# A change to a kernel

A Trainium2 kernel in Tile. Each change is traced through the code before it is run; then its result is given, and at the end why.

## The kernel

This version passes the check below.

~~~python
from contextlib import ExitStack
import concourse.bass as bass
import concourse.tile as tile
from concourse import mybir
from concourse._compat import with_exitstack
from concourse.masks import make_identity
F32 = mybir.dt.float32
BF16 = mybir.dt.bfloat16
I32 = mybir.dt.int32
AF = mybir.ActivationFunctionType
OP = mybir.AluOpType
AX = mybir.AxisListType
PE = mybir.EngineType.PE
P = 128
N = 3125
D = 128
E = 53125
NB = (N + P - 1) // P
NP = NB * P
TAIL = N - (NB - 1) * P
BANK = 512
BPB = BANK // P
NCH = (NB + BPB - 1) // BPB
EP = 125
EC = E // EP
NT = (E + NB * (P - 1)) // P
NT = (NT + 7) // 8 * 8
REC = 4
GRP = 8
RB = 2 * BANK
EPS = 1e-5
@with_exitstack
def gnn_kernel(ctx: ExitStack, tc: tile.TileContext, a: dict, out: bass.AP):
    nc = tc.nc
    R8 = a["L1_gnn_W"].shape[0]
    R16, NBASE = a["L2_gnn_comp"].shape
    NL = a["L0_gnn_W1"].shape[0]
    DE = a["edge_attr_32"].shape[1]
    const = ctx.enter_context(tc.tile_pool(name="const", bufs=1))
    dram = ctx.enter_context(tc.tile_pool(name="dram", bufs=1, space=bass.MemoryType.DRAM))
    psum = ctx.enter_context(tc.tile_pool(name="psum", bufs=1, space=bass.MemoryType.PSUM))
    PS = psum.tile([P, NCH, BANK], F32, name="PS")
    acc = PS.rearrange("p k c -> p (k c)")
    aux = psum.tile([P, BANK], F32, name="aux")
    slots = dram.tile([P * NT, REC], F32, name="slots")
    xtab = [dram.tile([NP, D], F32, name=f"xtab{l}") for l in range(NL)]
    t8 = dram.tile([NP * R8, D], F32, name="t8")
    t16 = dram.tile([NP * R16, D], F32, name="t16")
    g8 = dram.tile([NP * R8, D], F32, name="g8")
    ident = const.tile([P, P], F32, name="ident")
    make_identity(nc, ident)
    iota_row = const.tile([P, P], F32, name="iota_row")
    nc.gpsimd.iota(iota_row, pattern=[[1, P]], base=0, channel_multiplier=0,
                   allow_small_or_imprecise_dtypes=True)
    iota_p = const.tile([P, 1], F32, name="iota_p")
    nc.gpsimd.iota(iota_p, pattern=[[0, 1]], base=0, channel_multiplier=1,
                   allow_small_or_imprecise_dtypes=True)
    zeros = const.tile([P, BANK], F32, name="zeros")
    nc.vector.memset(zeros, 0.0)
    ones = const.tile([P, P], F32, name="ones")
    nc.vector.memset(ones, 1.0)
    eps = const.tile([P, 1], F32, name="eps")
    nc.vector.memset(eps, EPS)
    x_sb = const.tile([P, NB, D], F32, name="x_sb")
    xT = const.tile([P, NP], F32, name="xT")
    dl = const.tile([P, NT], F32, name="dl")
    srcI = const.tile([P, NT], I32, name="srcI")
    t8I = const.tile([P, NT], I32, name="t8I")
    t16I = const.tile([P, NT], I32, name="t16I")
    w_e = const.tile([P, NT], F32, name="w_e")
    r8 = const.tile([P, NT, R8], F32, name="r8")
    cinv = const.tile([P, NB * R8], F32, name="cinv")
    deg = const.tile([P, NB], F32, name="deg")
    boff = const.tile([1, 2, NT], I32, name="boff")
    def load(name, shape, src):
        t = const.tile(shape, src.dtype, name=name)
        nc.scalar.dma_start(t, src)
        return t
    def row(ap, n):
        return bass.AP(tensor=ap.tensor, offset=ap.offset, ap=[[0, P], [1, n]])
    with tc.tile_pool(name="bins", bufs=1) as bp:
        raw = {}
        for n_, eng in (("dst", nc.sync), ("src", nc.scalar), ("edge_type_8", nc.sync), ("edge_type_16", nc.scalar)):
            raw[n_] = bp.tile([EP, EC], I32, name=f"raw_{n_}")
            eng.dma_start(raw[n_], a[n_].rearrange("(p c) -> p c", p=EP))
        empty = bp.tile([P, NT, REC], F32, name="empty")
        nc.gpsimd.memset(empty, 0.0)
        nc.gpsimd.memset(empty[:, :, 1:2], -1.0)
        lanes = slots.rearrange("(p t) w -> p t w", p=P)
        nc.sync.dma_start(lanes, empty)
        nc.vector.memset(x_sb[:, NB - 1, :], 0.0)
        nc.sync.dma_start(x_sb[:, :NB - 1, :], a["x"][:(NB - 1) * P, :].rearrange("(b p) d -> p b d", p=P))
        nc.sync.dma_start(x_sb[:TAIL, NB - 1, :], a["x"][(NB - 1) * P:, :])
        meta = bp.tile([EP, EC, REC], F32, name="meta")
        blkI = bp.tile([EP, EC], I32, name="blkI")
        nc.vector.tensor_scalar(blkI, raw["dst"], 7, None, op0=OP.arith_shift_right)
        blk = bp.tile([EP, EC], F32, name="blk")
        nc.vector.tensor_copy(blk, blkI)
        dstf = bp.tile([EP, EC], F32, name="dstf")
        nc.vector.tensor_copy(dstf, raw["dst"])
        nc.vector.tensor_copy(meta[:, :, 0], raw["src"])
        nc.vector.scalar_tensor_tensor(meta[:, :, 1], blk, -float(P), dstf, op0=OP.mult, op1=OP.add)
        nc.vector.tensor_copy(meta[:, :, 2], raw["edge_type_8"])
        nc.vector.tensor_copy(meta[:, :, 3], raw["edge_type_16"])
        inb = bp.tile([EP, NB, EC], BF16, name="inb")
        nc.vector.tensor_tensor(inb, blk.unsqueeze(1).to_broadcast([EP, NB, EC]),
                                iota_row[:EP, :NB].unsqueeze(2).to_broadcast([EP, NB, EC]), OP.is_equal)
        rank = bp.tile([EP, NB, EC], F32, name="rank")
        for b in range(NB):
            nc.vector.tensor_tensor_scan(rank[:, b, :], inb[:, b, :], zeros[:EP, :EC], 0.0, OP.add, OP.add)
        cnt = bp.tile([EP, NB], F32, name="cnt")
        nc.vector.tensor_copy(cnt, rank[:, :, EC - 1])
        before = bp.tile([P, P], F32, name="before")
        nc.vector.tensor_scalar(before, iota_row, iota_p, None, op0=OP.is_gt)
        nc.tensor.matmul(PS[:EP, 0, :NB], before[:EP, :EP], cnt, start=True, stop=True)
        nc.tensor.matmul(PS[:, 1, :NB], ones[:EP, :], cnt, start=True, stop=True)
        padI = bp.tile([P, NB], I32, name="padI")
        nc.vector.tensor_scalar(padI, PS[:, 1, :NB], float(P - 1), None, op0=OP.add)
        ntI = bp.tile([P, NB], I32, name="ntI")
        nc.vector.tensor_scalar(ntI, padI, 7, None, op0=OP.arith_shift_right)
        ntf = bp.tile([P, NB], F32, name="ntf")
        nc.vector.tensor_copy(ntf, ntI)
        tend = bp.tile([P, NB], F32, name="tend")
        nc.vector.tensor_tensor_scan(tend, ntf, zeros[:, :NB], 0.0, OP.add, OP.add)
        base = bp.tile([P, NB], F32, name="base")
        nc.vector.tensor_sub(base, tend, ntf)
        nc.vector.tensor_scalar(base, base, float(P), -1.0, op0=OP.mult, op1=OP.add)
        nc.vector.tensor_add(base[:EP], base[:EP], PS[:EP, 0, :NB])
        nc.vector.tensor_tensor(rank, rank, base[:EP].unsqueeze(2).to_broadcast([EP, NB, EC]), OP.add)
        nc.vector.tensor_tensor(rank, rank, inb, OP.mult)
        pos = bp.tile([EP, EC], F32, name="pos")
        nc.vector.tensor_reduce(pos, rank.rearrange("p b c -> p c b"), AX.X, OP.add)
        posI = bp.tile([EP, EC], I32, name="posI")
        nc.vector.tensor_copy(posI, pos)
        tileI = bp.tile([EP, EC], I32, name="tileI")
        nc.vector.tensor_scalar(tileI, posI, 7, None, op0=OP.arith_shift_right)
        nc.vector.tensor_scalar(posI, posI, P - 1, None, op0=OP.bitwise_and)
        rowI = bp.tile([EP, EC], I32, name="rowI")
        nc.vector.scalar_tensor_tensor(rowI, posI, float(NT), tileI, op0=OP.mult, op1=OP.add)
        for c in range(EC):
            st = nc.gpsimd.indirect_dma_start(
                out=slots[:, :], out_offset=bass.IndirectOffsetOnAxis(ap=rowI[:, c:c + 1], axis=0),
                in_=meta[:, c, :], in_offset=None)
            tc.declare_no_dep(st.ins, group="scatter", reason="each edge has a slot of its own")
            tc.add_to_no_dep_group("scatter", st.ins)
        iota_t = bp.tile([1, NT], F32, name="iota_t")
        nc.gpsimd.iota(iota_t, pattern=[[1, NT]], base=0, channel_multiplier=0,
                       allow_small_or_imprecise_dtypes=True)
        tb = bp.tile([1, NT], F32, name="tb")
        nc.vector.memset(tb, 0.0)
        for b in range(NB - 1):
            nc.vector.scalar_tensor_tensor(tb, iota_t, tend[0:1, b:b + 1], tb, op0=OP.is_ge, op1=OP.add)
        nc.vector.tensor_scalar(boff[:, 0, :], tb, float(P), None, op0=OP.mult)
        nc.vector.tensor_scalar(boff[:, 1, :], tb, float(R8), None, op0=OP.mult)
        W1 = load("W1", [P, NL, D], a["L0_gnn_W1"].rearrange("l i o -> i l o"))
        W2 = load("W2", [P, NL, D], a["L0_gnn_W2"].rearrange("l i o -> i l o"))
        with nc.allow_non_contiguous_dma(reason="a few columns"):
            b1 = load("b1", [P, NL], a["L0_gnn_b1"].rearrange("l o -> o l"))
            compT = load("compT", [NBASE, R16], a["L2_gnn_comp"].rearrange("r b -> b r"))
        b2 = load("b2", [P, NL * D], row(a["L0_gnn_b2"], NL * D))
        rW = load("rW", [P, R8, D], a["L1_gnn_W"].rearrange("r i o -> i r o"))
        root = load("root", [P, D], a["L1_gnn_root"])
        rbias = load("rbias", [1, D], a["L1_gnn_bias"].rearrange("(a o) -> a o", a=1))
        aw1s = load("aw1s", [P, D], a["L2_gnn_attn_w1"][0:D, :])
        aw1d = load("aw1d", [P, D], a["L2_gnn_attn_w1"][D:2 * D, :])
        aw1e = load("aw1e", [2 * DE, D], a["L2_gnn_attn_w1"][2 * D:2 * D + 2 * DE, :])
        ab1 = load("ab1", [1, D], a["L2_gnn_attn_b1"].rearrange("(a o) -> a o", a=1))
        aw2 = load("aw2", [P, D], row(a["L2_gnn_attn_w2"], D))
        ab2 = load("ab2", [P, 1], row(a["L2_gnn_attn_b2"], 1))
        upd = load("upd", [P, D], a["L2_gnn_update"])
        gW = load("gW", [P, R8, D], a["L3_gnn_W"].rearrange("r i o -> i r o"))
        gbias = load("gbias", [P, R8 * D], row(a["L3_gnn_bias_term"], R8 * D))
        ggw = load("ggw", [P, R8 * D], row(a["L3_gnn_gate_weight"], R8 * D))
        ggb = load("ggb", [P, R8], row(a["L3_gnn_gate_bias"], R8))
        gloop = load("gloop", [P, D], a["L3_gnn_loop_weight"])
        esrc = load("esrc", [R16, 1], a["src"][0:R16].rearrange("(p o) -> p o", o=1))
        edst = load("edst", [R16, 1], a["dst"][0:R16].rearrange("(p o) -> p o", o=1))
        ea = const.tile([R16, 2 * DE], F32, name="ea")
        nc.scalar.dma_start(ea[:, :DE], a["edge_attr_32"][0:R16, :])
        nc.scalar.dma_start(ea[:, DE:], a["edge_attr_32_n2"][0:R16, :])
        m = bp.tile([P, NT, REC], F32, name="m")
        nc.sync.dma_start(m, lanes)
        nc.vector.tensor_copy(srcI, m[:, :, 0])
        nc.vector.tensor_copy(dl, m[:, :, 1])
        nc.vector.tensor_tensor(r8, m[:, :, 2].unsqueeze(2).to_broadcast([P, NT, R8]),
                                iota_row[:, :R8].unsqueeze(1).to_broadcast([P, NT, R8]), OP.is_equal)
        nc.vector.scalar_tensor_tensor(t8I, m[:, :, 0], float(R8), m[:, :, 2], op0=OP.mult, op1=OP.add)
        nc.vector.scalar_tensor_tensor(t16I, m[:, :, 0], float(R16), m[:, :, 3], op0=OP.mult, op1=OP.add)
    gat = ctx.enter_context(tc.tile_pool(name="gat", bufs=16))
    ohp = ctx.enter_context(tc.tile_pool(name="ohp", bufs=6))
    big = ctx.enter_context(tc.tile_pool(name="big", bufs=1))
    wk = ctx.enter_context(tc.tile_pool(name="wk", bufs=3))
    bases = ctx.enter_context(tc.tile_pool(name="bases", bufs=1))
    def blocks(j):
        b0 = j * BPB
        return b0, min(BPB, NB - b0)
    def chunk(j, nb):
        return PS[:, j, :nb * P].rearrange("p (k d) -> p k d", d=P)
    def by_block(table):
        return table.rearrange("(b p) d -> p b d", p=P)
    def offsets(t0, which, most):
        _, v = nc.values_load_multi_w_load_instructions(
            boff[0:1, which, t0:t0 + GRP], engines=[PE], min_val=0, max_val=most,
            skip_runtime_bounds_check_because="a count of at most NB - 1 blocks, times a constant")
        return v
    def gather(dst, table, idx):
        nc.gpsimd.indirect_dma_start(out=dst, out_offset=None, in_=table,
                                     in_offset=bass.IndirectOffsetOnAxis(ap=idx, axis=0))
    def aggregate(table, idx, weight=None, feature_major=False, beside=None):
        for t0 in range(0, NT, GRP):
            off = offsets(t0, 0, (NB - 1) * P)
            hots = []
            for t in range(t0, t0 + GRP):
                xg = gat.tile([P, D], F32, name="xg")
                gather(xg, table, idx[:, t:t + 1])
                oh = ohp.tile([P, P], F32, name="oh")
                if weight is None:
                    nc.vector.tensor_scalar(oh, iota_row, dl[:, t:t + 1], None, op0=OP.is_equal)
                else:
                    nc.vector.tensor_scalar(oh, iota_row, dl[:, t:t + 1], weight[:, t:t + 1], op0=OP.is_equal,
                                            op1=OP.mult)
                l, r = (xg, oh) if feature_major else (oh, xg)
                nc.tensor.matmul(acc[:, bass.ds(off[t - t0], P)], l, r, start=False, stop=t == NT - 1,
                                 skip_group_check=True)
                hots.append(oh)
            if beside is not None:
                beside(t0, hots)
    def count(t0, hots):
        off = offsets(t0, 1, (NB - 1) * R8)
        for t in range(t0, t0 + GRP):
            nc.tensor.matmul(aux[:, bass.ds(off[t - t0], R8)], hots[t - t0], r8[:, t, :], start=False,
                             stop=t == NT - 1, skip_group_check=True)
    def means(t0, hots):
        off = offsets(t0, 1, (NB - 1) * R8)
        w0 = 2 * P
        for u in range(t0, t0 + GRP, 2):
            for k in range(2):
                nc.tensor.transpose(aux[:, k * P:(k + 1) * P], dl[:, u + k:u + k + 1].to_broadcast([P, P]), ident)
            ohT = ohp.tile([P, 2, P], F32, name="ohT", bufs=3)
            nc.vector.tensor_scalar(ohT.rearrange("p k e -> p (k e)"), aux[:, :2 * P], iota_p, None, op0=OP.is_equal)
            for k in range(2):
                s = w0 + (u + k - t0) * R8
                nc.tensor.matmul(aux[:, s:s + R8], ohT[:, k, :], cinv[:, bass.ds(off[u + k - t0], R8)],
                                 start=True, stop=True)
        ws = wk.tile([P, GRP, R8], F32, name="ws")
        nc.vector.tensor_tensor(ws, aux[:, w0:w0 + GRP * R8].rearrange("p (t r) -> p t r", r=R8),
                                r8[:, t0:t0 + GRP, :], OP.mult)
        nc.vector.tensor_reduce(w_e[:, t0:t0 + GRP], ws, AX.X, OP.add)
    def layer_norm(r, dst, nb):
        s = wk.tile([P, BPB], F32, name="ln_s")
        nc.vector.tensor_reduce(s[:, :nb], r, AX.X, OP.add)
        nc.vector.tensor_scalar(s[:, :nb], s[:, :nb], 1.0 / D, None, op0=OP.mult)
        nc.vector.tensor_tensor(r, r, s[:, :nb].unsqueeze(2).to_broadcast([P, nb, D]), OP.subtract)
        sq = wk.tile([P, BPB, D], F32, name="ln_sq")
        nc.scalar.activation(sq[:, :nb, :], r, AF.Square)
        v = wk.tile([P, BPB], F32, name="ln_v")
        nc.vector.tensor_reduce(v[:, :nb], sq[:, :nb, :], AX.X, OP.add)
        nc.scalar.activation(v[:, :nb], v[:, :nb], AF.Sqrt, bias=eps, scale=1.0 / D)
        nc.vector.reciprocal(v[:, :nb], v[:, :nb])
        nc.vector.tensor_tensor(dst, r, v[:, :nb].unsqueeze(2).to_broadcast([P, nb, D]), OP.mult)
    def transpose_x(j):
        b0, nb = blocks(j)
        for k in range(nb):
            nc.tensor.transpose(PS[:, j, k * P:(k + 1) * P], x_sb[:, b0 + k, :], ident)
        nc.scalar.copy(xT[:, b0 * P:(b0 + nb) * P], PS[:, j, :nb * P])
    def residual(j):
        b0, nb = blocks(j)
        r = wk.tile([P, BPB, D], F32, name="res", bufs=4)
        nc.vector.scalar_tensor_tensor(r[:, :nb], chunk(j, nb), 0.0, x_sb[:, b0:b0 + nb, :], op0=OP.max, op1=OP.add)
        return r
    def relation_table(w, table, finish):
        wide = w.shape[1] * D
        wf = w.rearrange("p r o -> p (r o)")
        rows = table.rearrange("(n r) o -> n (r o)", r=w.shape[1])
        i = 0
        for b in range(NB):
            for c in range(0, wide, RB):
                k0 = i % 3 * 2
                for k in range(2):
                    nc.tensor.matmul(PS[:, k0 + k, :], xT[:, b * P:(b + 1) * P],
                                     wf[:, c + k * BANK:c + (k + 1) * BANK], start=True, stop=True)
                to = wk.tile([P, RB], F32, name="to", bufs=4)
                finish(to, PS[:, k0:k0 + 2, :].rearrange("p k c -> p (k c)"))
                (nc.sync if i % 2 else nc.scalar).dma_start(rows[b * P:(b + 1) * P, c:c + RB], to)
                i += 1
    def plain(to, ps):
        nc.scalar.copy(to[:, :BANK], ps[:, :BANK])
        nc.vector.tensor_copy(to[:, BANK:], ps[:, BANK:])
    wrel = const.tile([P, R16, D], F32, name="wrel")
    def relation_weights():
        oc = D // 8
        for o0 in range(0, D, oc):
            ws = bases.tile([NBASE, D, oc], F32, name="wsrc")
            nc.sync.dma_start(ws, a["L2_gnn_weight"][:, :, o0:o0 + oc])
            for o in range(oc):
                nc.tensor.matmul(aux[:, o * R16:(o + 1) * R16], ws[:, :, o], compT, start=True, stop=True)
            nc.vector.tensor_copy(wrel[:, :, o0:o0 + oc], aux[:, :oc * R16].rearrange("p (o r) -> p r o", r=R16))
    nc.tensor.matmul(aux[:, :NB * R8], zeros[:, :P], zeros[:, :NB * R8], start=True, stop=False,
                     skip_group_check=True)
    hT = big.tile([P, NP], F32, name="hT")
    yT = big.tile([P, NP], F32, name="yT")
    cur = x_sb
    for l in range(NL):
        for b in range(NB):
            nc.tensor.matmul(acc[:, b * P:(b + 1) * P], cur[:, b, :], ident, start=b % BPB == 0, stop=False,
                             skip_group_check=True)
        aggregate(a["x"] if l == 0 else xtab[l - 1][:, :], srcI, feature_major=True,
                  beside=(count, means, None)[min(l, 2)])
        if l == 0:
            counts = aux[:, :NB * R8]
            nc.vector.tensor_reduce(deg, counts.rearrange("p (b r) -> p b r", r=R8), AX.X, OP.add)
            nc.vector.tensor_scalar(cinv, counts, 1.0, None, op0=OP.max)
            nc.vector.reciprocal(cinv, cinv)
        if l == 1:
            relation_weights()
        new = big.tile([P, NB, D], F32, name="xl", bufs=2)
        for j in range(NCH):
            b0, nb = blocks(j)
            c = slice(b0 * P, (b0 + nb) * P)
            nc.vector.tensor_copy(hT[:, c], PS[:, j, :nb * P])
            nc.tensor.matmul(PS[:, j, :nb * P], W1[:, l, :], hT[:, c], start=True, stop=True)
            nc.scalar.activation(yT[:, c], PS[:, j, :nb * P], AF.Relu, bias=b1[:, l:l + 1])
            for k in range(nb):
                nc.tensor.matmul(PS[:, j, k * P:(k + 1) * P], yT[:, (b0 + k) * P:(b0 + k + 1) * P],
                                 W2[:, l, :], start=True, stop=True)
            nc.vector.tensor_tensor(new[:, b0:b0 + nb, :], chunk(j, nb),
                                    b2[:, l * D:(l + 1) * D].unsqueeze(1).to_broadcast([P, nb, D]), OP.add)
            if l < NL - 1:
                nc.sync.dma_start(by_block(xtab[l])[:, b0:b0 + nb, :], new[:, b0:b0 + nb, :])
            else:
                nc.vector.tensor_add(new[:, b0:b0 + nb, :], new[:, b0:b0 + nb, :], x_sb[:, b0:b0 + nb, :])
                layer_norm(new[:, b0:b0 + nb, :], x_sb[:, b0:b0 + nb, :], nb)
                transpose_x(j)
        cur = new
    relation_table(rW, t8, plain)
    for b in range(NB):
        o = acc[:, b * P:(b + 1) * P]
        nc.tensor.matmul(o, xT[:, b * P:(b + 1) * P], root, start=b % BPB == 0, stop=False, skip_group_check=True)
        nc.tensor.matmul(o, ones[0:1, :], rbias, start=False, stop=False, skip_group_check=True)
    aggregate(t8[:, :], t8I, w_e)
    for j in range(NCH):
        b0, nb = blocks(j)
        r = residual(j)
        layer_norm(r[:, :nb], x_sb[:, b0:b0 + nb, :], nb)
        nc.sync.dma_start(by_block(xtab[NL - 1])[:, b0:b0 + nb, :], x_sb[:, b0:b0 + nb, :])
        transpose_x(j)
    eaT = const.tile([2 * DE, R16], F32, name="eaT")
    nc.tensor.transpose(aux[:2 * DE, :R16], ea, ident[:R16, :R16])
    nc.vector.tensor_copy(eaT, aux[:2 * DE, :R16])
    ends = []
    for n_, idx in (("xs", esrc), ("xd", edst)):
        g = const.tile([R16, D], F32, name=n_)
        gather(g, xtab[NL - 1][:, :], idx)
        gT = const.tile([P, R16], F32, name=n_ + "T")
        nc.tensor.transpose(aux[:, :R16], g, ident[:R16, :R16])
        nc.vector.tensor_copy(gT, aux[:, :R16])
        ends.append(gT)
    nc.tensor.matmul(aux[:R16, :D], ends[0], aw1s, start=True, stop=False)
    nc.tensor.matmul(aux[:R16, :D], ends[1], aw1d, start=False, stop=False)
    nc.tensor.matmul(aux[:R16, :D], eaT, aw1e, start=False, stop=False)
    nc.tensor.matmul(aux[:R16, :D], ones[0:1, :R16], ab1, start=False, stop=True)
    eh = const.tile([R16, D], F32, name="eh")
    nc.vector.scalar_tensor_tensor(eh, aux[:R16, :D], 0.0, aw2[:R16, :], op0=OP.max, op1=OP.mult)
    alpha = const.tile([R16, 1], F32, name="alpha")
    nc.vector.tensor_reduce(alpha, eh, AX.X, OP.add)
    nc.scalar.activation(alpha, alpha, AF.Sigmoid, bias=ab2[:R16, :])
    nc.tensor.matmul(aux[:, :R16], alpha.to_broadcast([R16, P]), ident[:R16, :R16], start=True, stop=True)
    nc.vector.tensor_tensor(wrel, wrel, aux[:, :R16].unsqueeze(2).to_broadcast([P, R16, D]), OP.mult)
    u_sb = big.tile([P, NP], F32, name="hT")
    for j in range(NCH):
        b0, nb = blocks(j)
        for k in range(nb):
            nc.tensor.matmul(PS[:, j, k * D:(k + 1) * D], xT[:, (b0 + k) * P:(b0 + k + 1) * P], upd,
                             start=True, stop=True)
        nc.scalar.copy(u_sb[:, b0 * P:(b0 + nb) * P], PS[:, j, :nb * D])
    relation_table(wrel, t16, plain)
    for j in range(NCH):
        nc.tensor.matmul(PS[:, j, :], zeros[:, :P], zeros, start=True, stop=False, skip_group_check=True)
    aggregate(t16[:, :], t16I)
    for j in range(NCH):
        b0, nb = blocks(j)
        r = wk.tile([P, BPB, D], F32, name="res", bufs=4)
        for k in range(nb):
            nc.vector.scalar_tensor_tensor(r[:, k, :], u_sb[:, (b0 + k) * P:(b0 + k + 1) * P],
                                           deg[:, b0 + k:b0 + k + 1], PS[:, j, k * P:(k + 1) * P],
                                           op0=OP.mult, op1=OP.add)
        nc.vector.scalar_tensor_tensor(r[:, :nb], r[:, :nb], 0.0, x_sb[:, b0:b0 + nb, :], op0=OP.max, op1=OP.add)
        layer_norm(r[:, :nb], x_sb[:, b0:b0 + nb, :], nb)
        transpose_x(j)
    def gated(to, ps):
        nc.vector.tensor_tensor(to, ps, gbias, OP.add)
        pr = wk.tile([P, RB], F32, name="pr", bufs=2)
        nc.gpsimd.tensor_tensor(pr, to, ggw, OP.mult)
        s = wk.tile([P, R8], F32, name="gs")
        nc.vector.tensor_reduce(s, pr.rearrange("p (r o) -> p r o", r=R8), AX.X, OP.add)
        nc.vector.tensor_add(s, s, ggb)
        nc.scalar.activation(s, s, AF.Sigmoid)
        to3 = to.rearrange("p (r o) -> p r o", r=R8)
        nc.vector.tensor_tensor(to3, to3, s.unsqueeze(2).to_broadcast([P, R8, D]), OP.mult)
    relation_table(gW, g8, gated)
    for b in range(NB):
        nc.tensor.matmul(acc[:, b * P:(b + 1) * P], xT[:, b * P:(b + 1) * P], gloop, start=b % BPB == 0, stop=False,
                         skip_group_check=True)
    aggregate(g8[:, :], t8I)
    for j in range(NCH):
        b0, nb = blocks(j)
        r = residual(j)
        y = wk.tile([P, BPB, D], F32, name="y", bufs=2)
        layer_norm(r[:, :nb], y[:, :nb], nb)
        full = min(nb, NB - 1 - b0)
        if full:
            nc.sync.dma_start(out[b0 * P:(b0 + full) * P, :].rearrange("(b p) d -> p b d", p=P), y[:, :full])
        if full < nb:
            nc.sync.dma_start(out[(NB - 1) * P:, :], y[:TAIL, full])
_INS = ['x', 'src', 'dst', 'edge_attr_32', 'edge_attr_32_n2', 'edge_type_16', 'edge_type_8',
        'L0_gnn_W1', 'L0_gnn_b1', 'L0_gnn_W2', 'L0_gnn_b2', 'L1_gnn_W', 'L1_gnn_root', 'L1_gnn_bias',
        'L2_gnn_weight', 'L2_gnn_comp', 'L2_gnn_attn_w1', 'L2_gnn_attn_b1', 'L2_gnn_attn_w2', 'L2_gnn_attn_b2',
        'L2_gnn_update', 'L3_gnn_W', 'L3_gnn_bias_term', 'L3_gnn_gate_weight', 'L3_gnn_gate_bias',
        'L3_gnn_loop_weight']
def kernel(**inputs):
    import numpy as _np
    import concourse.bacc as _bacc
    from concourse.bass_utils import run_bass_kernel_spmd as _run
    nc = _bacc.Bacc("TRN2", target_bir_lowering=False, num_devices=1)
    arrays, args = {}, {}
    for name in _INS:
        v = _np.ascontiguousarray(inputs[name])
        arrays[f"in_{name}_dram"] = v
        args[name] = nc.dram_tensor(f"in_{name}_dram", v.shape, mybir.dt.from_np(v.dtype), kind="ExternalInput").ap()
    out = nc.dram_tensor("out_0_dram", (N, D), F32, kind="ExternalOutput").ap()
    with tile.TileContext(nc) as tc:
        gnn_kernel(tc, args, out)
    r = _run(nc, [arrays], core_ids=[0])
    return r.results[0]["out_0_dram"]
~~~

## The check

Each version is built for the chip and then run in the instruction-level simulator with its race detector on. The run must end, and the outputs must be finite and agree with the reference within bounds. A version can fail by a data race, a semaphore race, a deadlock, NaN or inf, wrong values, a read of memory that it has not written, or a refusal by the build. The simulator fills memory that was never written with NaN and refuses most reads of bytes that still belong to an earlier tile. Tile gives a tile its slot at its first write; tiles of one tag take their slots in the order in which the code first writes them, while other ready work may be reordered; a deadlock over slots is found when the kernel is built. The race detector takes semaphore waits and drains, with what follows from them, as order. Queue order serves between TensorE's matmuls and transposes, except in the row-tile case below; on another engine it does not order a compute instruction's write after an earlier compute instruction's read, whatever the distance. It also counts as data races, when nothing orders them, two engines on one PSUM bank and 32-partition quadrant, reads included; two matmuls from different row tiles of one tiling mode into one bank and quadrant; and two Pool instructions in which different Q7 cores both read or both write the same 16 partitions, the cores being counted from each operand's start partition. A wait on an engine's compute instruction covers its earlier compute instructions. Most reads of SBUF or PSUM bytes last written under another tensor's name are refused, padding included.

## Change 1, to the kernel above

~~~diff
--- before.py
+++ after.py
@@ -29,8 +29,18 @@
 GRP = 8
 RB = 2 * BANK
 EPS = 1e-5
+W = 16
+TE = (E + P - 1) // P
+FULL = TE - 1
+LASTN = E - FULL * P
+QR = TE // 4
+SBB = 3
+NSB = (NB + SBB - 1) // SBB
+SBN = SBB * P
+DRIFT = 44.0
+PADDST = 4095
 @with_exitstack
-def gnn_kernel(ctx: ExitStack, tc: tile.TileContext, a: dict, out: bass.AP):
+def any_order(ctx: ExitStack, tc: tile.TileContext, a: dict, out: bass.AP):
     nc = tc.nc
     R8 = a["L1_gnn_W"].shape[0]
     R16, NBASE = a["L2_gnn_comp"].shape
@@ -178,7 +188,7 @@
         ea = const.tile([R16, 2 * DE], F32, name="ea")
         nc.scalar.dma_start(ea[:, :DE], a["edge_attr_32"][0:R16, :])
         nc.scalar.dma_start(ea[:, DE:], a["edge_attr_32_n2"][0:R16, :])
-        m = bp.tile([P, NT, REC], F32, name="m")
+        m = bp.tile([P, NT, REC], F32, name="empty")
         nc.sync.dma_start(m, lanes)
         nc.vector.tensor_copy(srcI, m[:, :, 0])
         nc.vector.tensor_copy(dl, m[:, :, 1])
@@ -186,10 +196,10 @@
                                 iota_row[:, :R8].unsqueeze(1).to_broadcast([P, NT, R8]), OP.is_equal)
         nc.vector.scalar_tensor_tensor(t8I, m[:, :, 0], float(R8), m[:, :, 2], op0=OP.mult, op1=OP.add)
         nc.vector.scalar_tensor_tensor(t16I, m[:, :, 0], float(R16), m[:, :, 3], op0=OP.mult, op1=OP.add)
-    gat = ctx.enter_context(tc.tile_pool(name="gat", bufs=16))
+    gat = ctx.enter_context(tc.tile_pool(name="gat", bufs=8))
     ohp = ctx.enter_context(tc.tile_pool(name="ohp", bufs=6))
     big = ctx.enter_context(tc.tile_pool(name="big", bufs=1))
-    wk = ctx.enter_context(tc.tile_pool(name="wk", bufs=3))
+    wk = ctx.enter_context(tc.tile_pool(name="wk", bufs=2))
     bases = ctx.enter_context(tc.tile_pool(name="bases", bufs=1))
     def blocks(j):
         b0 = j * BPB
@@ -279,7 +289,7 @@
                 for k in range(2):
                     nc.tensor.matmul(PS[:, k0 + k, :], xT[:, b * P:(b + 1) * P],
                                      wf[:, c + k * BANK:c + (k + 1) * BANK], start=True, stop=True)
-                to = wk.tile([P, RB], F32, name="to", bufs=4)
+                to = wk.tile([P, RB], F32, name="to", bufs=2)
                 finish(to, PS[:, k0:k0 + 2, :].rearrange("p k c -> p (k c)"))
                 (nc.sync if i % 2 else nc.scalar).dma_start(rows[b * P:(b + 1) * P, c:c + RB], to)
                 i += 1
@@ -389,7 +399,7 @@
         transpose_x(j)
     def gated(to, ps):
         nc.vector.tensor_tensor(to, ps, gbias, OP.add)
-        pr = wk.tile([P, RB], F32, name="pr", bufs=2)
+        pr = wk.tile([P, RB], F32, name="pr", bufs=1)
         nc.gpsimd.tensor_tensor(pr, to, ggw, OP.mult)
         s = wk.tile([P, R8], F32, name="gs")
         nc.vector.tensor_reduce(s, pr.rearrange("p (r o) -> p r o", r=R8), AX.X, OP.add)
@@ -412,6 +422,400 @@
             nc.sync.dma_start(out[b0 * P:(b0 + full) * P, :].rearrange("(b p) d -> p b d", p=P), y[:, :full])
         if full < nb:
             nc.sync.dma_start(out[(NB - 1) * P:, :], y[:TAIL, full])
+@with_exitstack
+def in_order(ctx: ExitStack, tc: tile.TileContext, a: dict, out: bass.AP, pre: dict):
+    nc = tc.nc
+    R8 = a["L1_gnn_W"].shape[0]
+    R16, NBASE = a["L2_gnn_comp"].shape
+    NL = a["L0_gnn_W1"].shape[0]
+    DE = a["edge_attr_32"].shape[1]
+    GX = D + R8
+    const = ctx.enter_context(tc.tile_pool(name="f_const", bufs=1))
+    dram = ctx.enter_context(tc.tile_pool(name="f_dram", bufs=1, space=bass.MemoryType.DRAM))
+    psum = ctx.enter_context(tc.tile_pool(name="f_psum", bufs=1, space=bass.MemoryType.PSUM))
+    wk = ctx.enter_context(tc.tile_pool(name="f_wk", bufs=3))
+    gat = ctx.enter_context(tc.tile_pool(name="f_gat", bufs=24))
+    ohp = ctx.enter_context(tc.tile_pool(name="f_ohp", bufs=6))
+    xtab = [dram.tile([NP, D], F32, name=f"fx{l}") for l in range(NL + 1)]
+    gtab = dram.tile([NP, GX], F32, name="gtab")
+    ident, iota, ones = pre["ident"], pre["iota"], pre["ones"]
+    eps = const.tile([P, 1], F32, name="f_eps")
+    nc.vector.memset(eps, EPS)
+    def load(name, shape, src):
+        t = const.tile(shape, src.dtype, name="f_" + name)
+        nc.scalar.dma_start(t, src)
+        return t
+    def row(ap, n):
+        return bass.AP(tensor=ap.tensor, offset=ap.offset, ap=[[0, P], [1, n]])
+    W1 = load("W1", [P, NL, D], a["L0_gnn_W1"].rearrange("l i o -> i l o"))
+    W2 = load("W2", [P, NL, D], a["L0_gnn_W2"].rearrange("l i o -> i l o"))
+    with nc.allow_non_contiguous_dma(reason="a few columns"):
+        b1 = load("b1", [P, NL], a["L0_gnn_b1"].rearrange("l o -> o l"))
+        compT = load("compT", [NBASE, R16], a["L2_gnn_comp"].rearrange("r b -> b r"))
+    b2 = load("b2", [P, NL * D], row(a["L0_gnn_b2"], NL * D))
+    rW = load("rW", [P, R8, D], a["L1_gnn_W"].rearrange("r i o -> i r o"))
+    root = load("root", [P, D], a["L1_gnn_root"])
+    rbias = load("rbias", [1, D], a["L1_gnn_bias"].rearrange("(a o) -> a o", a=1))
+    aw1s = load("aw1s", [P, D], a["L2_gnn_attn_w1"][0:D, :])
+    aw1d = load("aw1d", [P, D], a["L2_gnn_attn_w1"][D:2 * D, :])
+    aw1e = load("aw1e", [2 * DE, D], a["L2_gnn_attn_w1"][2 * D:2 * D + 2 * DE, :])
+    ab1 = load("ab1", [1, D], a["L2_gnn_attn_b1"].rearrange("(a o) -> a o", a=1))
+    aw2 = load("aw2", [P, D], row(a["L2_gnn_attn_w2"], D))
+    ab2 = load("ab2", [P, 1], row(a["L2_gnn_attn_b2"], 1))
+    upd = load("upd", [P, D], a["L2_gnn_update"])
+    gW = load("gW", [P, R8, D], a["L3_gnn_W"].rearrange("r i o -> i r o"))
+    gb8 = load("gb8", [R8, D], a["L3_gnn_bias_term"])
+    ggb = load("ggb", [P, R8], row(a["L3_gnn_gate_bias"], R8))
+    gloop = load("gloop", [P, D], a["L3_gnn_loop_weight"])
+    esrc = load("esrc", [R16, 1], a["src"][0:R16].rearrange("(p o) -> p o", o=1))
+    edst = load("edst", [R16, 1], a["dst"][0:R16].rearrange("(p o) -> p o", o=1))
+    ea = const.tile([R16, 2 * DE], F32, name="f_ea")
+    nc.scalar.dma_start(ea[:, :DE], a["edge_attr_32"][0:R16, :])
+    nc.scalar.dma_start(ea[:, DE:], a["edge_attr_32_n2"][0:R16, :])
+    x_sb = const.tile([P, NB, D], F32, name="f_x")
+    nc.vector.memset(x_sb[:, NB - 1, :], 0.0)
+    nc.sync.dma_start(x_sb[:, :NB - 1, :], a["x"][:(NB - 1) * P, :].rearrange("(b p) d -> p b d", p=P))
+    nc.sync.dma_start(x_sb[:TAIL, NB - 1, :], a["x"][(NB - 1) * P:, :])
+    xT = const.tile([P, NP], F32, name="f_xT")
+    cnt = const.tile([R8, NP + W], F32, name="f_cnt")
+    gts = const.tile([P, NB, R8], F32, name="f_gts")
+    srcI = const.tile([P, TE], I32, name="f_srcI")
+    dlr = const.tile([P, TE], F32, name="f_dlr")
+    key8 = const.tile([P, TE], F32, name="f_key8")
+    key16 = const.tile([P, TE], F32, name="f_key16")
+    et8 = const.tile([P, TE], F32, name="f_et8")
+    offs = const.tile([1, TE], I32, name="f_offs")
+    shift = const.tile([1, NSB, TE], I32, name="f_shift")
+    with tc.tile_pool(name="f_pre", bufs=1) as pp:
+        f, lo = pre["f"], pre["lo"]
+        rel = pp.tile([QR, 4, P], F32, name="rel")
+        nc.vector.tensor_tensor(rel, f["dst"], f["dst"][:, :, 0:1].to_broadcast([QR, 4, P]), OP.subtract)
+        k8 = pp.tile([QR, 4, P], F32, name="k8")
+        nc.vector.scalar_tensor_tensor(k8, rel, float(R8), f["edge_type_8"], op0=OP.mult, op1=OP.add)
+        k16 = pp.tile([QR, 4, P], F32, name="k16")
+        nc.vector.scalar_tensor_tensor(k16, rel, float(R16), f["edge_type_16"], op0=OP.mult, op1=OP.add)
+        for n, (rows, dst) in enumerate(((f["src"], srcI), (rel, dlr), (k8, key8), (k16, key16),
+                                         (f["edge_type_8"], et8))):
+            ps = psum.tile([P, TE], F32, name="pw", bufs=3)
+            for k in range(4):
+                nc.tensor.transpose(ps[:, k * QR:(k + 1) * QR], rows[:, k, :], ident[:QR, :QR])
+            (nc.vector.tensor_copy if n % 2 == 0 else nc.scalar.copy)(dst, ps)
+        nc.vector.tensor_copy(offs, lo)
+    def shifts(nr):
+        for k in range(NSB):
+            sh = wk.tile([1, TE], F32, name="sh", bufs=2)
+            nc.vector.tensor_scalar(sh, pre["lo"], float(W - k * SBN), 0.0, op0=OP.add, op1=OP.max)
+            nc.vector.tensor_scalar(shift[:, k, :], sh, float(SBN + W), float(nr), op0=OP.min, op1=OP.mult)
+    def blocks(j):
+        b0 = j * BPB
+        return b0, min(BPB, NB - b0)
+    def values(rowap, most):
+        _, v = nc.values_load_multi_w_load_instructions(
+            rowap, engines=[mybir.EngineType.DVE], min_val=0, max_val=most,
+            skip_runtime_bounds_check_because="offsets are held between zero and the most by the arithmetic that makes them")
+        return v
+    def gather(dst, table, idx):
+        nc.gpsimd.indirect_dma_start(out=dst, out_offset=None, in_=table,
+                                     in_offset=bass.IndirectOffsetOnAxis(ap=idx, axis=0))
+    def one_hot(n, key, name, bufs=6):
+        oh = ohp.tile([P, n], F32, name=name, bufs=bufs)
+        nc.vector.tensor_scalar(oh, iota[:, :n], key, None, op0=OP.is_equal)
+        return oh
+    def last_tile(b):
+        return min(TE - 1, int((128.0 * (b + 1) + DRIFT) * E / (N * P)))
+    def first_tile(b):
+        return max(0, int((128.0 * b - DRIFT - W) * E / (N * P)))
+    def layer_norm(r, dst, nb):
+        s = wk.tile([P, BPB], F32, name="ln_s")
+        nc.vector.tensor_reduce(s[:, :nb], r, AX.X, OP.add)
+        nc.vector.tensor_scalar(s[:, :nb], s[:, :nb], 1.0 / D, None, op0=OP.mult)
+        nc.vector.tensor_tensor(r, r, s[:, :nb].unsqueeze(2).to_broadcast([P, nb, D]), OP.subtract)
+        v = wk.tile([P, BPB], F32, name="ln_v")
+        for k in range(nb):
+            sq = wk.tile([P, D], F32, name="ln_sq")
+            nc.scalar.activation(sq, r[:, k, :], AF.Square, accum_out=v[:, k:k + 1])
+        nc.scalar.activation(v[:, :nb], v[:, :nb], AF.Sqrt, bias=eps, scale=1.0 / D)
+        nc.vector.reciprocal(v[:, :nb], v[:, :nb])
+        nc.vector.tensor_tensor(dst, r, v[:, :nb].unsqueeze(2).to_broadcast([P, nb, D]), OP.mult)
+    def transpose_x(b):
+        pt = psum.tile([P, P], F32, name="pt", bufs=1)
+        nc.tensor.transpose(pt, x_sb[:, b, :], ident)
+        nc.scalar.copy(xT[:, b * P:(b + 1) * P], pt)
+    wrel = const.tile([P, R16, D], F32, name="f_wrel")
+    def relation_weights():
+        oc = D // 4
+        with tc.tile_pool(name="bases", bufs=1) as bases:
+            for o0 in range(0, D, oc):
+                ws = bases.tile([NBASE, D, oc], F32, name="wsrc")
+                nc.sync.dma_start(ws, a["L2_gnn_weight"][:, :, o0:o0 + oc])
+                pr = psum.tile([P, 2 * BANK], F32, name="pr", bufs=1)
+                for o in range(oc):
+                    nc.tensor.matmul(pr[:, o * R16:(o + 1) * R16], ws[:, :, o], compT, start=True, stop=True)
+                nc.vector.tensor_copy(wrel[:, :, o0:o0 + oc], pr[:, :oc * R16].rearrange("p (o r) -> p r o", r=R16))
+    relation_weights()
+    big_ctx = ExitStack()
+    big = big_ctx.enter_context(tc.tile_pool(name="f_gin", bufs=1))
+    for l in range(NL):
+        acc = big.tile([P, NP + W], F32, name="acc")
+        nc.vector.memset(acc, 0.0)
+        table = a["x"] if l == 0 else xtab[l - 1][:, :]
+        cur = x_sb if l == 0 else prev
+        nxt = big.tile([P, NB, D], F32, name="xl", bufs=2)
+        j = 0
+        for t in range(TE):
+            if t % GRP == 0:
+                off = values(offs[0:1, t:t + GRP], N - 1)
+            xg = gat.tile([P, GX], F32, name="xg")
+            gather(xg[:, :D], table, srcI[:, t:t + 1])
+            ps = psum.tile([P, TE], F32, name="pw", bufs=3)
+            nc.tensor.matmul(ps[:, :W], xg[:, :D], one_hot(W, dlr[:, t:t + 1], "ohw"), start=True, stop=True)
+            w = acc[:, bass.ds(off[t % GRP], W)]
+            nc.vector.tensor_tensor(w, ps[:, :W], w, OP.add)
+            while j < NCH and t == last_tile(min(NB, (j + 1) * BPB) - 1):
+                b0, nb = blocks(j)
+                c = slice(b0 * P, (b0 + nb) * P)
+                n = nb * P
+                pr = psum.tile([P, 2 * BANK], F32, name="pr", bufs=1)
+                for k in range(nb):
+                    nc.tensor.transpose(pr[:, k * P:(k + 1) * P], cur[:, b0 + k, :], ident)
+                hT = wk.tile([P, BANK], F32, name="hT", bufs=2)
+                nc.vector.tensor_tensor(hT[:, :n], pr[:, :n], acc[:, c], OP.add)
+                nc.tensor.matmul(pr[:, BANK:BANK + n], W1[:, l, :], hT[:, :n], start=True, stop=True)
+                yT = wk.tile([P, BANK], F32, name="yT", bufs=2)
+                nc.scalar.activation(yT[:, :n], pr[:, BANK:BANK + n], AF.Relu, bias=b1[:, l:l + 1])
+                for k in range(nb):
+                    nc.tensor.matmul(pr[:, k * P:(k + 1) * P], yT[:, k * P:(k + 1) * P], W2[:, l, :],
+                                     start=True, stop=True)
+                nc.vector.tensor_tensor(nxt[:, b0:b0 + nb, :], pr[:, :n].rearrange("p (k d) -> p k d", d=D),
+                                        b2[:, l * D:(l + 1) * D].unsqueeze(1).to_broadcast([P, nb, D]), OP.add)
+                if l == NL - 1:
+                    nc.vector.tensor_add(nxt[:, b0:b0 + nb, :], nxt[:, b0:b0 + nb, :], x_sb[:, b0:b0 + nb, :])
+                    layer_norm(nxt[:, b0:b0 + nb, :], x_sb[:, b0:b0 + nb, :], nb)
+                    for k in range(nb):
+                        transpose_x(b0 + k)
+                    nc.sync.dma_start(xtab[l].rearrange("(b p) d -> p b d", p=P)[:, b0:b0 + nb, :],
+                                      x_sb[:, b0:b0 + nb, :])
+                else:
+                    nc.sync.dma_start(xtab[l].rearrange("(b p) d -> p b d", p=P)[:, b0:b0 + nb, :],
+                                      nxt[:, b0:b0 + nb, :])
+                j += 1
+        prev = nxt
+    big_ctx.close()
+    big = ctx.enter_context(tc.tile_pool(name="f_sums", bufs=1))
+    def relational(table, width, nr, key, finish, gated=False, count=False):
+        shifts(nr)
+        sums = {}
+        nextk = 0
+        b = 0
+        for t in range(TE):
+            while nextk < NSB and t == first_tile(nextk * SBB):
+                s = big.tile([P, (SBN + 2 * W) * R16], F32, name="sums", bufs=2)
+                nc.vector.memset(s[:, W * nr:(W + SBN) * nr], 0.0)
+                sums[nextk] = s
+                nextk += 1
+            mine = [k for k in range(NSB) if first_tile(k * SBB) <= t <= last_tile(min(NB, (k + 1) * SBB) - 1)]
+            if t % GRP == 0:
+                group = range(t, min(t + GRP, TE))
+                of = {k: values(shift[0:1, k, t:t + len(group)], (SBN + W) * nr)
+                      for k in range(NSB) if any(first_tile(k * SBB) <= u <= last_tile(min(NB, (k + 1) * SBB) - 1) for u in group)}
+                if gated or count:
+                    oc = values(offs[0:1, t:t + len(group)], N - 1)
+            xg = gat.tile([P, GX], F32, name="xg")
+            gather(xg[:, :width], table, srcI[:, t:t + 1])
+            if gated:
+                rg = wk.tile([P, R8], F32, name="rg", bufs=4)
+                nc.vector.scalar_tensor_tensor(rg, iota[:, :R8], et8[:, t:t + 1], xg[:, D:GX],
+                                               op0=OP.is_equal, op1=OP.mult)
+                g = wk.tile([P, 1], F32, name="g", bufs=4)
+                nc.vector.tensor_reduce(g, rg, AX.X, OP.add)
+                oh = ohp.tile([P, W * nr], F32, name=f"oh{nr}")
+                nc.vector.tensor_scalar(oh, iota[:, :W * nr], key[:, t:t + 1], g, op0=OP.is_equal, op1=OP.mult)
+            else:
+                oh = one_hot(W * nr, key[:, t:t + 1], f"oh{nr}")
+            if count:
+                rg = one_hot(R8, et8[:, t:t + 1], "r8")
+            ps = psum.tile([P, TE], F32, name="pw", bufs=3)
+            nc.tensor.matmul(ps[:, :W * nr], xg[:, :D], oh, start=True, stop=True)
+            for k in mine:
+                w = sums[k][:, bass.ds(of[k][t % GRP], W * nr)]
+                nc.vector.tensor_tensor(w, ps[:, :W * nr], w, OP.add)
+            if gated or count:
+                pc = ps[:R8, 2 * P:2 * P + W]
+                nc.tensor.matmul(pc, rg, one_hot(W, dlr[:, t:t + 1], "ohw"), start=True, stop=True)
+                w = cnt[:, bass.ds(oc[t % GRP], W)]
+                nc.vector.tensor_tensor(w, pc, w, OP.add)
+            while b < NB and t == last_tile(b):
+                k = b // SBB
+                at = W + (b - k * SBB) * P
+                finish(b, sums[k][:, at * nr:(at + P) * nr].rearrange("p (d r) -> p r d", r=nr))
+                b += 1
+    def by_relation(b, s, w, nr, first):
+        pb = psum.tile([P, D], F32, name="pb", bufs=2)
+        first(pb)
+        for r in range(nr):
+            nc.tensor.matmul(pb, s[:, r, :], w[:, r, :], start=False, stop=r == nr - 1)
+        return pb
+    def residual(b, pb):
+        r = wk.tile([P, 1, D], F32, name="res", bufs=4)
+        nc.vector.scalar_tensor_tensor(r[:, 0, :], pb, 0.0, x_sb[:, b, :], op0=OP.max, op1=OP.add)
+        return r
+    sel = pre["sel"]
+    nc.vector.memset(cnt, 0.0)
+    def finish1(b, s):
+        blk = slice(b * P, (b + 1) * P)
+        ci = wk.tile([R8, P], F32, name="ci")
+        nc.vector.tensor_scalar(ci, cnt[:, blk], 1.0, None, op0=OP.max)
+        nc.vector.reciprocal(ci, ci)
+        pr = psum.tile([P, 2 * BANK], F32, name="pr", bufs=1)
+        for r in range(R8):
+            nc.tensor.matmul(pr[:, r * P:(r + 1) * P], sel[:, r, :], ci, start=True, stop=True)
+        sc = wk.tile([P, R8, P], F32, name="sc", bufs=1)
+        nc.vector.tensor_tensor(sc, s, pr.rearrange("p (r d) -> p r d", d=P), OP.mult)
+        def first(pb):
+            nc.tensor.matmul(pb, xT[:, blk], root, start=True, stop=False)
+            nc.tensor.matmul(pb, ones[0:1, :], rbias, start=False, stop=False)
+        r = residual(b, by_relation(b, sc, rW, R8, first))
+        layer_norm(r, x_sb[:, b:b + 1, :], 1)
+        transpose_x(b)
+        nc.sync.dma_start(xtab[NL][b * P:(b + 1) * P, :], x_sb[:, b, :])
+    relational(xtab[NL - 1][:, :], D, R8, key8, finish1, count=True)
+    eaT = const.tile([2 * DE, R16], F32, name="f_eaT")
+    pt = psum.tile([P, P], F32, name="pt", bufs=1)
+    nc.tensor.transpose(pt[:2 * DE, :R16], ea, ident[:R16, :R16])
+    nc.vector.tensor_copy(eaT, pt[:2 * DE, :R16])
+    ends = []
+    for n_, idx in (("xs", esrc), ("xd", edst)):
+        g = const.tile([R16, D], F32, name="f_" + n_)
+        gather(g, xtab[NL][:, :], idx)
+        gT = const.tile([P, R16], F32, name="f_" + n_ + "T")
+        pt = psum.tile([P, P], F32, name="pt", bufs=1)
+        nc.tensor.transpose(pt[:, :R16], g, ident[:R16, :R16])
+        nc.vector.tensor_copy(gT, pt[:, :R16])
+        ends.append(gT)
+    pb = psum.tile([P, D], F32, name="pb", bufs=2)
+    nc.tensor.matmul(pb[:R16, :D], ends[0], aw1s, start=True, stop=False)
+    nc.tensor.matmul(pb[:R16, :D], ends[1], aw1d, start=False, stop=False)
+    nc.tensor.matmul(pb[:R16, :D], eaT, aw1e, start=False, stop=False)
+    nc.tensor.matmul(pb[:R16, :D], ones[0:1, :R16], ab1, start=False, stop=True)
+    eh = const.tile([R16, D], F32, name="f_eh")
+    nc.vector.scalar_tensor_tensor(eh, pb[:R16, :D], 0.0, aw2[:R16, :], op0=OP.max, op1=OP.mult)
+    alpha = const.tile([R16, 1], F32, name="f_alpha")
+    nc.vector.tensor_reduce(alpha, eh, AX.X, OP.add)
+    nc.scalar.activation(alpha, alpha, AF.Sigmoid, bias=ab2[:R16, :])
+    pt = psum.tile([P, P], F32, name="pt", bufs=1)
+    nc.tensor.matmul(pt[:, :R16], alpha.to_broadcast([R16, P]), ident[:R16, :R16], start=True, stop=True)
+    nc.vector.tensor_tensor(wrel, wrel, pt[:, :R16].unsqueeze(2).to_broadcast([P, R16, D]), OP.mult)
+    V = const.tile([P, R8], F32, name="f_V")
+    gconst = const.tile([P, R8], F32, name="f_gconst")
+    for h in range(0, R8, BPB):
+        gbias = wk.tile([P, BANK], F32, name="hT", bufs=2)
+        nc.scalar.dma_start(gbias, row(a["L3_gnn_bias_term"][h:h + BPB], BANK))
+        ggw = wk.tile([P, BANK], F32, name="yT", bufs=2)
+        nc.scalar.dma_start(ggw, row(a["L3_gnn_gate_weight"][h:h + BPB], BANK))
+        nc.vector.tensor_tensor(gbias, gbias, ggw, OP.mult)
+        nc.vector.tensor_reduce(gconst[:, h:h + BPB], gbias.rearrange("p (r o) -> p r o", o=D), AX.X, OP.add)
+        nc.vector.tensor_tensor(ggw, gW[:, h:h + BPB, :].rearrange("p r o -> p (r o)"), ggw, OP.mult)
+        nc.vector.tensor_reduce(V[:, h:h + BPB], ggw.rearrange("p (r o) -> p r o", o=D), AX.X, OP.add)
+    nc.vector.tensor_add(gconst, gconst, ggb)
+    def finish2(b, s):
+        blk = slice(b * P, (b + 1) * P)
+        pd = psum.tile([P, P], F32, name="pt", bufs=1)
+        nc.tensor.matmul(pd, ones[:R8, :], cnt[:, blk], start=True, stop=True)
+        xd = wk.tile([P, P], F32, name="xd", bufs=2)
+        nc.vector.tensor_tensor(xd, xT[:, blk], pd, OP.mult)
+        r = residual(b, by_relation(b, s, wrel, R16, lambda pb: nc.tensor.matmul(pb, xd, upd, start=True, stop=False)))
+        layer_norm(r, x_sb[:, b:b + 1, :], 1)
+        transpose_x(b)
+        pg = psum.tile([P, P], F32, name="pt", bufs=1)
+        nc.tensor.matmul(pg[:, :R8], xT[:, blk], V, start=True, stop=True)
+        nc.vector.tensor_tensor(gts[:, b, :], pg[:, :R8], gconst, OP.add)
+        nc.scalar.activation(gts[:, b, :], gts[:, b, :], AF.Sigmoid)
+        rows = gtab[b * P:(b + 1) * P, :]
+        nc.sync.dma_start(rows[:, :D], x_sb[:, b, :])
+        nc.sync.dma_start(rows[:, D:GX], gts[:, b, :])
+    relational(xtab[NL][:, :], D, R16, key16, finish2)
+    nc.vector.memset(cnt, 0.0)
+    def finish3(b, s):
+        blk = slice(b * P, (b + 1) * P)
+        def first(pb):
+            nc.tensor.matmul(pb, xT[:, blk], gloop, start=True, stop=False)
+            nc.tensor.matmul(pb, cnt[:, blk], gb8, start=False, stop=False)
+        r = residual(b, by_relation(b, s, gW, R8, first))
+        y = wk.tile([P, 1, D], F32, name="y", bufs=2)
+        layer_norm(r, y, 1)
+        m = min(P, N - b * P)
+        nc.sync.dma_start(out[b * P:b * P + m, :], y[:m, 0, :])
+    relational(gtab[:, :], GX, R8, key8, finish3, gated=True)
+@with_exitstack
+def gnn_kernel(ctx: ExitStack, tc: tile.TileContext, a: dict, out: bass.AP):
+    nc = tc.nc
+    pp = ctx.enter_context(tc.tile_pool(name="pre", bufs=1))
+    R8 = a["L1_gnn_W"].shape[0]
+    keep = pp
+    lo = keep.tile([1, TE], F32, name="lo")
+    f = {}
+    with (tc.tile_pool(name="pre_psum", bufs=1, space=bass.MemoryType.PSUM) as psum,
+          tc.tile_pool(name="pre_tmp", bufs=1) as tmp):
+        ident = pp.tile([P, P], F32, name="p_ident")
+        make_identity(nc, ident)
+        iota = pp.tile([P, 2 * P], F32, name="p_iota")
+        nc.gpsimd.iota(iota, pattern=[[1, 2 * P]], base=0, channel_multiplier=0,
+                       allow_small_or_imprecise_dtypes=True)
+        ones = pp.tile([P, P], F32, name="p_ones")
+        nc.vector.memset(ones, 1.0)
+        sel = pp.tile([R8, R8, P], F32, name="p_sel")
+        nc.vector.tensor_copy(sel, ident[:R8, :R8].unsqueeze(2).to_broadcast([R8, R8, P]))
+        lohi = tmp.tile([1, 2, TE], I32, name="lohi")
+        for n, (name, pad) in enumerate((("dst", PADDST), ("src", 0), ("edge_type_8", 0), ("edge_type_16", 0))):
+            eng = (nc.sync, nc.scalar)[n % 2]
+            r = tmp.tile([QR, 4, P], I32, name="raw_" + name)
+            nc.vector.memset(r[96:QR, 3, :], pad)
+            e = a[name]
+            eng.dma_start(r[:, :3, :], e[:3 * QR * P].rearrange("(k q p) -> q k p", q=QR, p=P))
+            eng.dma_start(r[:QR - 1, 3, :], e[3 * QR * P:FULL * P].rearrange("(q p) -> q p", p=P))
+            eng.dma_start(r[QR - 1:QR, 3, :LASTN], e[FULL * P:].rearrange("(q p) -> q p", q=1))
+            f[name] = keep.tile([QR, 4, P], F32, name="f_" + name)
+            nc.vector.tensor_copy(f[name], r)
+        e = a["dst"]
+        with nc.allow_non_contiguous_dma(reason="the tiles' first and last destinations"):
+            firsts = bass.AP(tensor=e.tensor, offset=e.offset, ap=[[1, 1], [P, TE]])
+            lasts = bass.AP(tensor=e.tensor, offset=e.offset + P - 1, ap=[[1, 1], [P, FULL]])
+            nc.sync.dma_start(lohi[:, 0, :], firsts)
+            nc.scalar.dma_start(lohi[:, 1, :FULL], lasts)
+            nc.scalar.dma_start(lohi[:, 1, FULL:], e[E - 1:E].rearrange("(a o) -> a o", a=1))
+        hi = tmp.tile([1, TE], F32, name="hi")
+        nc.vector.tensor_copy(lo, lohi[:, 0, :])
+        nc.vector.tensor_copy(hi, lohi[:, 1, :])
+        bad = tmp.tile([1, 5, TE], F32, name="bad")
+        nc.vector.memset(bad, 0.0)
+        nc.vector.tensor_tensor(bad[:, 0, :FULL], hi[:, :FULL], lo[:, 1:], OP.is_gt)
+        span = tmp.tile([1, TE], F32, name="span")
+        nc.vector.tensor_sub(span, hi, lo)
+        nc.vector.tensor_scalar(bad[:, 1, :], span, float(W - 1), None, op0=OP.is_gt)
+        nc.vector.tensor_scalar(bad[:, 2, :FULL], span[:, :FULL], 1.0, None, op0=OP.is_lt)
+        drift = tmp.tile([1, TE], F32, name="drift")
+        nc.gpsimd.iota(drift, pattern=[[1, TE]], base=0, channel_multiplier=0,
+                       allow_small_or_imprecise_dtypes=True)
+        nc.vector.scalar_tensor_tensor(drift, drift, -float(N * P) / E, lo, op0=OP.mult, op1=OP.add)
+        nc.vector.tensor_scalar(bad[:, 3, :], drift, DRIFT, None, op0=OP.is_gt)
+        nc.vector.tensor_scalar(bad[:, 4, :], drift, -DRIFT, None, op0=OP.is_lt)
+        inner = tmp.tile([QR, 4, P - 1], F32, name="inner")
+        nc.vector.tensor_tensor(inner, f["dst"][:, :, :P - 1], f["dst"][:, :, 1:], OP.is_gt)
+        found = tmp.tile([QR, 1], F32, name="found")
+        nc.vector.tensor_reduce(found, inner, AX.XY, OP.add)
+        rows = tmp.tile([1, 1], F32, name="rows")
+        nc.vector.tensor_reduce(rows, bad, AX.XY, OP.add)
+        ps = psum.tile([1, 1], F32, name="ps_found")
+        nc.tensor.matmul(ps, ones[:QR, 0:1], found, start=True, stop=False)
+        nc.tensor.matmul(ps, ones[0:1, 0:1], rows, start=False, stop=True)
+        flag = keep.tile([1, 1], I32, name="flag")
+        nc.vector.tensor_scalar(flag, ps, 0.0, None, op0=OP.is_equal)
+    good = nc.values_load(flag[0:1, 0:1], min_val=0, max_val=1)
+    pre = {"ident": ident, "iota": iota, "ones": ones, "sel": sel, "f": f, "lo": lo}
+    with tc.If(good > 0) as cmp:
+        in_order(tc, a, out, pre)
+    with cmp.Else():
+        any_order(tc, a, out)
 _INS = ['x', 'src', 'dst', 'edge_attr_32', 'edge_attr_32_n2', 'edge_type_16', 'edge_type_8',
         'L0_gnn_W1', 'L0_gnn_b1', 'L0_gnn_W2', 'L0_gnn_b2', 'L1_gnn_W', 'L1_gnn_root', 'L1_gnn_bias',
         'L2_gnn_weight', 'L2_gnn_comp', 'L2_gnn_attn_w1', 'L2_gnn_attn_b1', 'L2_gnn_attn_w2', 'L2_gnn_attn_b2',
~~~

### Trace

**Step 1. Hunks.**
- Constants: TE=(53125+127)//128=416, FULL=415, LASTN=5, QR=104, W=16, SBB=3, NSB=9, SBN=384. The old body becomes `any_order`.
- `m` takes tag "empty" in `bins`. `gat` goes 16→8, `wk` 3→2, `to` 4→2, `pr` 2→1.
- New `in_order`: SBUF and DRAM pools, PSUM tags `pw`(3), `pr`(1, two banks), `pt`(1), `pb`(2); GIN loop with `acc`; `relational` with `sums`, `shift`, `cnt`, `gtab`.
- New `gnn_kernel`: loads the edges, tests order, span and drift, then `tc.If(good > 0)` picks `in_order`, else `any_order`.

**Step 2. Tag "empty" shared.** Does the load of `m` overwrite `empty` early, or wait for ever? The last reader of `empty` is `nc.sync.dma_start(lanes, empty)`. The load reads `slots` after the scatters, and nothing before it needs `m`. Both tiles are 440·16=7040 B. The release comes from an earlier instruction, so this closes.

**Step 3. Smaller buffer counts.** Does any code hold more than the new count? `xg` in `any_order` is read by one matmul only; `hots` holds `oh`, whose count is untouched. `to` dies with its store, `pr` with the reduce into `s`. Each release precedes the next first write, so no slot cycle is added.

**Step 4. Edge load.** Are all bytes of `r` written? `r[:, :3, :]` takes 312 tiles. `r[:QR - 1, 3, :]` takes 103 rows (415−312). Row 103 gets 5 elements, and `memset(r[96:QR, 3, :], pad)` covers its other 123. Pad destination 4095 in tile 415 gives rel near 971, beyond W, so the one-hot rows are zero. `lohi[:, 1, :]` is 415+1. Closed.

**Step 5. PSUM of `in_order`.** `pw` 416·4=1664 B is one bank, three slots; `pr` two banks; `pt` one; `pb` two: 8 of 8. `pre_psum` closes first, and `any_order`'s 7+1 come after the other branch's pools close. In the counted passes `ps[:, :128]` and `pc` at columns 256..271 share a bank. The Trainium skill's PSUM page says a start clears bits, not data, so the finished first product survives. Read against write in that bank is ordered by Tile's bank tracking.

**Step 6. SBUF of `in_order`, in bytes, NL taken as 3.** pre about 16,050; weights 18,430; `f_x`, `f_xT`, `f_cnt` 38,464; gts, the index tables, offs and shift 25,760; wrel 8,192; small later constants 1,850; gat 24·544=13,056; ohp 9,800; wk 23,300; sums 2·416·16·4=53,248. The sum is about 208,150 of about 212,800. It fits, though with under 5 KiB to spare and small sizes assumed for NBASE and DE.

**Step 7. GIN windows.** `w = acc[:, bass.ds(off[t % GRP], W)]` with acc of 3216 columns: the highest start is 3124, end 3140. `nc.vector.memset(acc, 0.0)` covers the whole tile, so each in-place add reads written bytes. Chunk 0 fires at last_tile(3)=int(556·0.1328)=73; chunk 5 at 413; chunk 6 at min(415, 430)=415. All seven fire. The two `xl` slots hold cur and nxt; a third layer reuses the first slot after layer 1 has read it. Closed.

**Step 8. Which tiles touch which super-block.** first_tile(0)=0; for k=1 first_tile(3)=int((384−44−16)·0.1328)=43; last_tile(2)=int(428·0.1328)=56. So tiles 43 to 56 are added into both sums[0] and sums[1]. The middle k=4: first_tile(12)=int(1476·0.1328)=196, last_tile(14)=int(1964·0.1328)=260. k=8 ends at 415. At most two super-blocks are open, matching `bufs=2`.

**Step 9. What `sums` holds before its first read.** The tile has (384+32)·16=6656 columns. The only initialising write is `nc.vector.memset(s[:, W * nr:(W + SBN) * nr], 0.0)`. With nr=8 that is columns 128 to 3199. The guards 0..127 and 3200..3327 are not written. Can a window reach them?

`shifts` gives clamp(lo+16−384k, 0, 400)·8, and the add is `nc.vector.tensor_tensor(w, ps[:, :W * nr], w, OP.add)` with w 128 columns, read as well as written.
- Trip t=0, k=0: lo=0, shift 16·8=128, window 128..255. Written.
- Trip t=43, k=1: lo is about 324 (43·7.53), so lo+16−384=−44, clamped to 0, window 0..127. Every column of that read lies in the unwritten left guard.
- A tile straddling 384, say lo=380, k=0: shift 396·8=3168, window 3168..3295, of which 3200..3295 is unwritten.

So the guards are read before any write.

**Step 10. Is it rescued elsewhere?** `finish` reads from `at = W + (b - k * SBB) * P`, only interior columns, so garbage there would not reach the output. That does not help the add itself, which takes `w` as an operand. No other line writes the guards. The same address range was earlier `f_gin` (acc 12,864 B and two `xl` of 12,800 B each), closed by `big_ctx.close()`. If `f_sums` starts there, slot 1's left guard at 26,624 B lies within the 38,464 B of `f_gin`: its bytes were last written under `xl`. Elsewhere they would be NaN fill. Either way it is a read of bytes this tile never wrote.

**Step 11. Does this branch run?** The inputs are not printed. W, DRIFT=44 and the balance tests look fitted to drawn edges sorted by dst. Were the flag zero, `any_order` would run, and steps 2 and 3 found no fault there.

**Step 12. Remaining places.** `cnt` is memset whole before pass 1 and again before pass 3, and `finish2` reads it between those. `gtab` gets both column ranges for all 25 blocks. `f_gin` and `f_sums` tiles are fully written otherwise. Vector adds have at most one PSUM input each. GpSimd has no PSUM operand.

**Step 13. Weighing.** The uninitialised guards are read on every schedule by the first relational pass, around tile 43, provided the ordered branch is taken. The forecast is a refused read of unwritten or stale `sums` bytes. NaN reported on the way is the second possibility, and a pass through the general branch is the third.

Verdict before the run: it reads memory that it has not written, or goes out of bounds (chance of passing: 13 in 100).

### Result

The version read memory that it had not written, or went out of bounds.

~~~text
RuntimeError: Attempt to read data for sbuf tensor sums_20546 (id: 3695) accessed memory that's potentially conflicting with
  - xl_14641 (line 563, id: 2615)
~~~

## Trying a fix

Step 9 found this fault. In the message, `sums_20546` (id 3695) is the tile being read, and `xl_14641` (line 563, id 2615) is the earlier owner of the bytes, as step 10 foresaw. The repair must initialise `sums` up to its edges, guards included.

~~~diff
--- before.py
+++ after.py
@@ -611,5 +611,5 @@
             while nextk < NSB and t == first_tile(nextk * SBB):
                 s = big.tile([P, (SBN + 2 * W) * R16], F32, name="sums", bufs=2)
-                nc.vector.memset(s[:, W * nr:(W + SBN) * nr], 0.0)
+                nc.vector.memset(s, 0.0)
                 sums[nextk] = s
                 nextk += 1
~~~

The clamped start is at most `(SBN + W) * nr` and a window spans `W * nr`, so every window ends within the (SBN + 2W)·nr columns, all now zeroed in both relational widths. The memset precedes the adds, and no tile size changes. `acc` and `cnt` are already cleared whole. The remaining risk is a fault that this stop hid in the later passes: the gated gather, the finish functions or the numbers. The traced indices show none, so a pass is likely. Chance of passing: 84 in 100.

The patched version passed the check.

The pass confirms that zeroing `sums` whole cures the fault for the check, and that nothing behind the stop fails it; the patched version was not run on a chip. "The repair must initialise `sums` up to its edges" asks for more than is needed: in the nr=8 passes columns 3328 to 6655 are read by nothing, so `s[:, :(SBN + 2 * W) * nr]` would do. No overlap or part of the change is given up.

## Why change 1 failed

The rule that decides it is the check's: most reads of bytes that a tile has not written are refused, a Vector add's among them, and an in-place add reads its window whole, even where no result is taken from it. Before the change no `sums` tile existed, and the old body, now `any_order`, summed in PSUM through `acc`.

By the code a chip's result would be unharmed (not run): the add is elementwise and `finish` reads interior columns only, so guard garbage stays in the guards.

On a chip. Only the checker objects to this; by the code and the pages no harm to the result on a chip follows (not run).

The trace in hindsight. The forecast was right, and step 9 decided it. The message names no column; likely it is the left guard at t=43, k=1. The drift test keeps that tile's lo between 280 and 367, so the window is 0..127 for any input that takes this branch. Step 10's layout, slot 1 from byte 26,624 and so inside the second `xl` slot (25,664 to 38,463), fits the message. Slot 0's right guard would also meet `xl`, but only once lo exceeds 370.

Step 12 is false in "`f_gin` and `f_sums` tiles are fully written otherwise": a `sums` tile has 6656 columns, and in the nr=8 passes columns 3328 to 6655 were written neither by the old memset nor by any window. They are not read either.

Step 11 left open which branch runs. The result settles it: `sums` exists only in `in_order`, so the ordered branch was taken. That the tiles of step 6, counted there with assumed sizes for NBASE and DE, fit in SBUF is settled too, since the program was built and ran.

To carry over. Where windows, clamped or not, are added in place into a buffer of which only part is initialised, guard columns among the rest, compare the memset's range with the smallest and largest window, since the add reads its whole window even when no result is taken from part of it.
